# A change to a kernel

A Trainium2 kernel in raw Bass. Each change is traced through the code before it is run; then its result is given, and at the end why.

## The inputs

From the reference program:

~~~python
kernel_name = 'mk_recurrent_d1_jaxref_r4_5c8bf4'
~~~

The reference program's inputs, by name, type and shape:

~~~text
L0_attn_x: float32 [8, 512, 256]
L0_attn_W1q: float32 [256, 256]
L0_attn_b1q: float32 [256]
L0_attn_W2q: float32 [256, 256]
L0_attn_b2q: float32 [256]
L0_attn_W1k: float32 [256, 256]
L0_attn_b1k: float32 [256]
L0_attn_W2k: float32 [256, 256]
L0_attn_b2k: float32 [256]
L0_attn_W1v: float32 [256, 256]
L0_attn_b1v: float32 [256]
L0_attn_W2v: float32 [256, 256]
L0_attn_b2v: float32 [256]
L0_attn_ln_w: float32 [256]
L0_attn_ln_b: float32 [256]
L0_ffn_W1: float32 [1024, 256]
L0_ffn_b1: float32 [1024]
L0_ffn_W2: float32 [256, 1024]
L0_ffn_b2: float32 [256]
~~~

## The kernel

This version passes the check below.

~~~python
import concourse.bass as bass
from concourse import mybir
from contextlib import ExitStack
FP32 = mybir.dt.float32
FP32R = mybir.dt.float32r
ALU = mybir.AluOpType
ACT = mybir.ActivationFunctionType
P = 128
B, T, C = 8, 512, 256
F = 4 * C
TT = T // P
CK = C // P
FT = F // P
EPS = 1e-5
INV_SCALE = 1.0 / float((C * T) ** 0.5)
FULL = (("hi", "hi"), ("lo", "hi"), ("hi", "lo"))
AT_L1, AT_K, AT_V, AT_F1, AT_D, AT_S, AT_Y0, AT_Y1, AT_O, AT_Y2 = 0, 6, 8, 10, 18, 19, 23, 24, 25, 29
FILLS, BANKS = 32, 8
AT_NONE = (30, 31)
ORDER = (2, 3, 0, 1, 4, 5)
AT_X0, AT_X1 = 2, 30
S_COLS = [T - j * P for j in range(TT)]
S_AT = [sum(S_COLS[:j]) for j in range(TT)]
COL_B1, COL_B2, COL_F1 = 0, 6, 10
ROW_B2V, ROW_F2, ROW_LNW, ROW_LNB = range(4)
WARM_UP = 9
def gated_block(nc, x, x_t, x_norm_rows, w_qkv, w1t, w2t, cols, rows, out):
    ctx = ExitStack()
    with ctx:
        def sb(name, shape, dt=FP32):
            return ctx.enter_context(nc.sbuf_tensor(name, shape, dt))
        def sem(name):
            return ctx.enter_context(nc.semaphore(name))
        ident = sb("ident", [P, P])
        ones = sb("ones", [P, P])
        ones_r = sb("ones_r", [P, P], FP32R)
        causal = sb("causal", [P, P])
        neg_half = sb("neg_half", [P, TT])
        col = sb("col", [P, 18])
        row = sb("row", [P, 4, C])
        z_bias = sb("z_bias", [P, CK])
        d_weight = sb("d_weight", [P, CK])
        d_const = sb("d_const", [P, 1])
        w = {"hi": sb("w_hi", [P, 5, CK, C], FP32R), "lo": sb("w_lo", [P, 5, CK, C], FP32R)}
        w1q = sb("w1q", [P, CK, F], FP32R)
        w2q = sb("w2q", [P, FT, C], FP32R)
        x_all = sb("x_all", [P, B, TT, C])
        xn = sb("xn", [P, TT, C])
        y = sb("y", [P, TT, C])
        gw = sb("gw", [P, TT, C])
        v32 = sb("v32", [P, TT, C])
        v = {"hi": sb("v_hi", [P, TT, C], FP32R), "lo": sb("v_lo", [P, TT, C], FP32R)}
        abs_sum = sb("abs_sum", [P, 2])
        thr = sb("thr", [P, 2])
        neg_thr = sb("neg_thr", [P, 2])
        x_stats = sb("x_stats", [P, TT, 6])
        x_part = sb("x_part", [P, 4, TT])
        x_norm = sb("x_norm", [P, 2, TT])
        x_mean, x_rstd = x_norm[:, 0], x_norm[:, 1]
        x_var = sb("x_var", [P, TT])
        small = sb("small", [P, 48])
        eps, v_shift, o_ms = small[:, 0:1], small[:, 8:8 + CK + 1], small[:, 16:16 + TT]
        o_var = sb("o_var", [P, TT])
        o_rstd = sb("o_rstd", [P, TT])
        xT32 = y[:].rearrange("p t c -> p (t c)").rearrange("p (k t) -> p k t", k=CK)
        x_norm_all = xn[:].rearrange("p t c -> p (t c)")
        x_mean_all, x_rstd_all = (x_norm_all.rearrange("q (p n t) -> q n t p", n=2, t=TT)[:, n] for n in range(2))
        xT = {"hi": sb("xT_hi", [P, CK, T], FP32R), "lo": sb("xT_lo", [P, CK, T], FP32R)}
        raw_qkv = sb("raw_qkv", [P, 6, CK, C])
        g_both = sb("g", [P, 2, 6, T], FP32R)
        g = {"hi": g_both[:, 0], "lo": g_both[:, 1]}
        r = {"hi": sb("r_hi", [P, FT, T], FP32R), "lo": sb("r_lo", [P, FT, T], FP32R)}
        z = {"hi": sb("z_hi", [P, CK, T], FP32R), "lo": sb("z_lo", [P, CK, T], FP32R)}
        e32 = sb("e32", [P, T])
        e = {"hi": sb("e_hi", [P, T], FP32R), "lo": sb("e_lo", [P, T], FP32R)}
        s32 = sb("s32", [P, sum(S_COLS)])
        s = {"hi": sb("s_hi", [P, sum(S_COLS)], FP32R), "lo": sb("s_lo", [P, sum(S_COLS)], FP32R)}
        d = sb("d", [P, TT])
        w2q_raw = sb("w2q_raw", [P, CK, C + 1])
        o_square = sb("o_square", [P, TT, C])
        bank = [ctx.enter_context(nc.psum_tensor(f"bank{n}", [P, T], FP32)) for n in range(BANKS)]
        GAMMA = (bank[3][:, 0:1], bank[3][:, 1:2])
        FOLD = (bank[6], bank[7])
        FOLD_Z, FOLD_D = bank[5][:, 0:CK], bank[5][:, CK:CK + 1]
        RAW1, RAW2 = B - 4, B - 2
        raw1 = x_all[:, RAW1:RAW1 + 2].rearrange("p a t c -> p (a t c)").rearrange("p (k f) -> p k f", k=CK)
        raw2 = x_all[:, RAW2:RAW2 + 2].rearrange("p a t c -> p (a t c)").rearrange("p (f c) -> p f c", f=FT)
        flags = s32[:]
        FQ = 5
        less = gw[:, 0:FT - FQ]
        abs_out = r["lo"][:, 0:4].rearrange("p a t -> p (a t)")
        x0_loaded = [sem(f"x0_loaded{h}") for h in range(2)]
        x_loaded, cols_loaded, rows_loaded = sem("x_loaded"), sem("cols_loaded"), sem("rows_loaded")
        qkv_loaded = [sem(f"qkv_loaded{n}") for n in range(6)]
        raw1_loaded, raw2_loaded = sem("raw1_loaded"), sem("raw2_loaded")
        ident_zero, consts_made, causal_filled = sem("ident_zero"), sem("consts_made"), sem("causal_filled")
        ones_rounded = sem("ones_rounded")
        w_hi_made, w_split, w2v_hi_made, w2v_split = (
            sem("w_hi_made"), sem("w_split"), sem("w2v_hi_made"), sem("w2v_split"))
        folded, biases_folded, fold_hi_made, fold_read = sem("folded"), sem("biases_folded"), sem("fold_hi_made"), sem("fold_read")
        abs1_summed, abs2_summed, gamma_summed, thr_made = sem("abs1_summed"), sem("abs2_summed"), sem("gamma_summed"), sem("thr_made")
        gelu_loaded = sem("gelu_loaded")
        flags_made, w1_quantized, w2_quantized = sem("flags_made"), sem("w1_quantized"), sem("w2_quantized")
        x_stats_made, x_var_made, x_rstd_made, xn_made = (
            sem("x_stats_made"), sem("x_var_made"), sem("x_rstd_made"), sem("xn_made"))
        x0_stats_made, x0_var_made, x0_rstd_made = (
            [sem(f"{n}{h}") for h in range(2)] for n in ("x0_stats_made", "x0_var_made", "x0_rstd_made"))
        b2q_beside, wq_hi_made, wq_split, wv_hi_made, wv_split, bias_read, xn1_made = (
            sem("b2q_beside"), sem("wq_hi_made"), sem("wq_split"), sem("wv_hi_made"), sem("wv_split"),
            sem("bias_read"), sem("xn1_made"))
        less_made, more_made, w2_rest_quantized = sem("less_made"), sem("more_made"), sem("w2_rest_quantized")
        xT_summed, l1_summed, f1_summed, z_summed, d_summed, v_summed, y_summed, s_summed, o_summed = (
            sem(n) for n in ("xT_summed", "l1_summed", "f1_summed", "z_summed", "d_summed", "v_summed", "y_summed",
                             "s_summed", "o_summed"))
        l1_whole, f1_whole = sem("l1_whole"), sem("f1_whole")
        d_read, v_read, y_read, s_read, o_read = (
            sem(n) for n in ("d_read", "v_read", "y_read", "s_read", "o_read"))
        xT_loaded, x_norm_stored, x_norm_loaded = sem("xT_loaded"), sem("x_norm_stored"), sem("x_norm_loaded")
        xT_centred, xT_normalised = sem("xT_centred"), sem("xT_normalised")
        xT_hi_made, xT_split = sem("xT_hi_made"), sem("xT_split")
        g_split, r_split = sem("g_split"), sem("r_split")
        e_half, e_made, e_hi_made, e_split = sem("e_half"), sem("e_made"), sem("e_hi_made"), sem("e_split")
        z_hi_made, z_split = sem("z_hi_made"), sem("z_split")
        v_hi_made, v_split = sem("v_hi_made"), sem("v_split")
        s_hi_made, s_split, s_part_made = sem("s_hi_made"), sem("s_split"), sem("s_part_made")
        silu_made, s_made, s_gated = sem("silu_made"), sem("s_made"), sem("s_gated")
        v_shift_made, v_centred = sem("v_shift_made"), sem("v_centred")
        o_ms_made, o_var_made, o_rstd_made = sem("o_ms_made"), sem("o_var_made"), sem("o_rstd_made")
        out_made, stored = sem("out_made"), sem("stored")
        STAGES = ((AT_L1, 6, g_split, 6, 0), (AT_K, 2, z_split, 2, 0), (AT_V, 2, v_read, 2, 0),
                  (AT_D, 1, d_read, TT, TT - 1), (AT_F1, FT, r_split, FT, 0), (AT_S, TT, s_read, TT, 0),
                  (AT_Y0, 1, y_read, 3, 0), (AT_Y1, 1, y_read, 3, 1), (AT_O, TT, o_read, TT, 0),
                  (AT_Y2, 1, y_read, 3, 2))
        def reading_of(at):
            if at in AT_NONE:
                at -= BANKS
            for first, fills, read, per_batch, before in STAGES:
                if first <= at < first + fills:
                    return read, per_batch, before + at - first + 1
        block = ctx.enter_context(nc.Block())
        @block.sync
        def _(sp):
            def load_x(b):
                sp.dma_start(x_all[:, b], x[b].rearrange("(t p) c -> p t c", p=P)).then_inc(x_loaded, 16)
            def load_square(n):
                sp.dma_start(raw_qkv[:, n], w_qkv[n].rearrange("(k p) c -> p k c", p=P)).then_inc(qkv_loaded[n], 16)
            sp.dma_start(x_all[:, 0, 0:2], x[0, 0:2 * P].rearrange("(t p) c -> p t c", p=P)).then_inc(x0_loaded[0], 16)
            sp.dma_start(w2q_raw[:, :, 0:C], w_qkv[3].rearrange("(k p) c -> p k c", p=P)).then_inc(qkv_loaded[3], 16)
            load_square(1)
            load_square(4)
            load_square(0)
            load_x(1)
            load_square(2)
            load_square(5)
            sp.dma_start(raw1, w1t.rearrange("(k p) f -> p k f", p=P)).then_inc(raw1_loaded, 16)
            sp.dma_start(raw2, w2t.rearrange("(f p) c -> p f c", p=P)).then_inc(raw2_loaded, 16)
            def load_xT(b):
                sp.dma_start(xT32, x_t[b].rearrange("(k p) t -> p k t", p=P)).then_inc(xT_loaded, 16)
            def spread_x_norm(b):
                sp.wait_ge(x_rstd_made, b)
                sp.dma_start(x_norm_rows[b], x_norm[:]).then_inc(x_norm_stored, 16)
                sp.wait_ge(x_norm_stored, 16 * b - 16)
                sp.dma_start(x_norm_all, x_norm_rows[b].rearrange("(o p) n t -> o (p n t)", o=1).broadcast_to((P, 2 * T))
                             ).then_inc(x_norm_loaded, 16)
            for b in range(2, RAW1):
                sp.wait_ge(x_loaded, 16 * b - 16)
                load_x(b)
            sp.wait_ge(w1_quantized, 2)
            sp.wait_ge(w2_quantized, 1)
            sp.wait_ge(w2_rest_quantized, 1)
            with sp.Fori(RAW1, B) as b:
                sp.wait_ge(x_loaded, 16 * b - 16)
                load_x(b)
            def store(b, t, tiles, ready):
                sp.wait_ge(out_made, ready)
                sp.dma_start(out[b, t * P:(t + tiles) * P].rearrange("(t p) c -> p t c", p=P),
                             x_all[:, b, t:t + tiles]).then_inc(stored, 16)
            sp.wait_ge(xT_summed, 2 * CK)
            with sp.Fori(1, B - 1) as i:
                store(i - 1, 0, 2, 2 * i - 1)
                store(i - 1, 2, 2, 2 * i)
                load_xT(i + 1)
                spread_x_norm(i + 1)
            store(B - 2, 0, 2, 2 * B - 3)
            store(B - 2, 2, 2, 2 * B - 2)
            store(B - 1, 0, 2, 2 * B - 1)
            store(B - 1, 2, 1, 2 * B)
            sp.wait_ge(stored, 16 * (2 * B + 1))
        @block.gpsimd
        def _(pool):
            nc.gpsimd.memset(ident[:], 0.0).then_inc(ident_zero, 1)
            nc.gpsimd.memset(neg_half[:], -0.5).then_inc(consts_made, 1)
            nc.gpsimd.memset(eps, EPS).then_inc(consts_made, 1)
            pool.wait_ge(ident_zero, 1)
            nc.gpsimd.affine_select(out=ident[:], in_=ident[:], compare_op=ALU.not_equal, fill=1.0, base=0,
                                    pattern=[[-1, P]], channel_multiplier=1).then_inc(consts_made, 1)
            nc.gpsimd.memset(ones[:], 1.0).then_inc(consts_made, 1)
            nc.gpsimd.memset(causal[:], INV_SCALE).then_inc(causal_filled, 1)
            pool.wait_ge(causal_filled, 1)
            nc.gpsimd.affine_select(out=causal[:], in_=causal[:], compare_op=ALU.is_ge, fill=0.0, base=0,
                                    pattern=[[1, P]], channel_multiplier=-1).then_inc(consts_made, 1)
            def x_rstd_of(b):
                pool.wait_ge(x_var_made, b)
                nc.gpsimd.tensor_tensor(x_rstd, x_var[:], neg_half[:], ALU.pow).then_inc(x_rstd_made, 1)
            pool.wait_ge(consts_made, 5)
            for h in range(2):
                half = slice(2 * h, 2 * h + 2)
                pool.wait_ge(x0_var_made[h], 1)
                nc.gpsimd.tensor_tensor(x_rstd[:, half], x_var[:, half], neg_half[:, half],
                                        ALU.pow).then_inc(x0_rstd_made[h], 1)
            pool.wait_ge(xn_made, TT)
            pool.wait_ge(qkv_loaded[0], 16)
            nc.gpsimd.tensor_copy(w["hi"][:, 0], raw_qkv[:, 0]).then_inc(wq_hi_made, 1)
            pool.wait_ge(wq_hi_made, 1)
            nc.gpsimd.tensor_tensor(w["lo"][:, 0], raw_qkv[:, 0], w["hi"][:, 0].bitcast(FP32),
                                    ALU.subtract).then_inc(wq_split, 1)
            pool.wait_ge(qkv_loaded[2], 16)
            nc.gpsimd.tensor_copy(w["hi"][:, 2], raw_qkv[:, 2]).then_inc(wv_hi_made, 1)
            pool.wait_ge(wv_hi_made, 1)
            nc.gpsimd.tensor_tensor(w["lo"][:, 2], raw_qkv[:, 2], w["hi"][:, 2].bitcast(FP32),
                                    ALU.subtract).then_inc(wv_split, 1)
            x_rstd_of(1)
            pool.wait_ge(x_rstd_made, 1)
            pool.wait_ge(xT_summed, CK)
            for t in range(TT):
                nc.gpsimd.tensor_scalar(xn[:, t], x_all[:, 1, t], x_mean[:, t:t + 1], x_rstd[:, t:t + 1],
                                        ALU.subtract, ALU.mult).then_inc(xn1_made, 1)
            pool.wait_ge(v_shift_made, CK + 1)
            for k in range(CK):
                nc.gpsimd.tensor_scalar(raw_qkv[:, 5, k], raw_qkv[:, 5, k], v_shift[:, k:k + 1], None,
                                        ALU.add).then_inc(v_centred, 1)
            nc.gpsimd.tensor_scalar(row[:, ROW_B2V], row[:, ROW_B2V], v_shift[:, CK:CK + 1], None,
                                    ALU.add).then_inc(v_centred, 1)
            pool.wait_ge(v_centred, CK + 1)
            nc.gpsimd.tensor_copy(w["hi"][:, 4], raw_qkv[:, 5]).then_inc(w2v_hi_made, 1)
            pool.wait_ge(w2v_hi_made, 1)
            nc.gpsimd.tensor_tensor(w["lo"][:, 4], raw_qkv[:, 5], w["hi"][:, 4].bitcast(FP32),
                                    ALU.subtract).then_inc(w2v_split, 1)
            def quantise_rest():
                rest = slice(FQ, FT)
                pool.wait_ge(thr_made, 4)
                nc.gpsimd.tensor_scalar(less, raw2[:, rest], neg_thr[:, 1:2], None, ALU.is_lt).then_inc(less_made, 1)
                nc.gpsimd.tensor_scalar(w2q[:, rest], raw2[:, rest], thr[:, 1:2], None, ALU.is_gt).then_inc(more_made, 1)
                pool.wait_ge(less_made, 1)
                pool.wait_ge(more_made, 1)
                nc.gpsimd.tensor_tensor(w2q[:, rest], w2q[:, rest].bitcast(FP32), less,
                                        ALU.subtract).then_inc(w2_rest_quantized, 1)
            def xT_centre(k):
                half = xT32[:, k].rearrange("q (t p) -> q t p", t=TT)
                nc.gpsimd.tensor_tensor(half, half, x_mean_all, ALU.subtract).then_inc(xT_centred, 1)
            def xT_scale(b, k):
                half = xT32[:, k].rearrange("q (t p) -> q t p", t=TT)
                pool.wait_ge(xT_centred, CK * (b - 2) + k + 1)
                nc.gpsimd.tensor_tensor(half, half, x_rstd_all, ALU.mult).then_inc(xT_normalised, 1)
            def batch(i, first=False, second_last=False, last=False):
                if first:
                    pool.wait_ge(w1_quantized, 2)
                    quantise_rest()
                    pool.wait_ge(w2_quantized, 1)
                elif not last:
                    pool.wait_ge(xT_loaded, 16 * i)
                    pool.wait_ge(x_norm_loaded, 16 * i)
                    for k in range(CK):
                        xT_centre(k)
                        xT_scale(i + 1, k)
                if not first:
                    pool.wait_ge(v_read, 2 * i + 2)
                    nc.gpsimd.tensor_tensor(v["hi"][:].rearrange("p t c -> p (t c)"), v32[:].rearrange("p t c -> p (t c)"),
                                            ones[:, 0:1].broadcast_to((P, TT * C)), ALU.mult).then_inc(v_hi_made, 1)
                pool.wait_ge(v_hi_made, i + 1)
                nc.gpsimd.tensor_tensor(v["lo"][:], v32[:], v["hi"][:].bitcast(FP32),
                                        ALU.subtract).then_inc(v_split, 1)
                def o_rstd_of(h):
                    half = slice(2 * h, 2 * h + 2)
                    pool.wait_ge(o_var_made, 2 * i + h + 1)
                    nc.gpsimd.tensor_tensor(o_rstd[:, half], o_var[:, half], neg_half[:, half],
                                            ALU.pow).then_inc(o_rstd_made, 1)
                def offset(h):
                    half = slice(2 * h, 2 * h + 2)
                    pool.wait_ge(o_read, 4 * i + 2 * h + 2)
                    nc.gpsimd.tensor_tensor(gw[:, half], gw[:, half], row[:, ROW_LNB:ROW_LNB + 1].broadcast_to((P, 2, C)),
                                            ALU.add).then_inc(s_made, 1)
                o_rstd_of(0)
                o_rstd_of(1)
                if not last:
                    offset(0)
                    offset(1)
                    if not second_last:
                        x_rstd_of(i + 2)
            pool.wait_ge(rows_loaded, 16)
            batch(0, first=True)
            with pool.Fori(1, B - 2) as i:
                batch(i)
            batch(B - 2, second_last=True)
            batch(B - 1, last=True)
        @block.scalar
        def _(act):
            act.dma_start(x_all[:, 0, 2:4], x[0, 2 * P:T].rearrange("(t p) c -> p t c", p=P)).then_inc(x0_loaded[1], 16)
            act.dma_start(col[:], cols).then_inc(cols_loaded, 16)
            act.wait_ge(consts_made, 5)
            nc.scalar.activation(v_shift[:, 0:1], eps, ACT.Gelu).then_inc(gelu_loaded, 1)
            nc.scalar.copy(ones_r[:], ones[:]).then_inc(ones_rounded, 1)
            act.wait_ge(cols_loaded, 16)
            nc.scalar.copy(w2q_raw[:, :, C], col[:, COL_B2:COL_B2 + CK]).then_inc(b2q_beside, 1)
            def weight_hi(n, raw):
                act.wait_ge(qkv_loaded[raw], 16)
                nc.scalar.copy(w["hi"][:, n], raw_qkv[:, raw]).then_inc(w_hi_made, 1)
            def abs_sum2():
                act.wait_ge(raw2_loaded, 16)
                nc.scalar.activation(abs_out, raw2.rearrange("p a b -> p (a b)"), ACT.Abs,
                                     accum_out=abs_sum[:, 1:2]).then_inc(abs2_summed, 1)
            def v_shifts():
                act.wait_ge(qkv_loaded[5], 16)
                act.wait_ge(rows_loaded, 16)
                act.wait_ge(gelu_loaded, 1)
                for k, src in enumerate([raw_qkv[:, 5, 0], raw_qkv[:, 5, 1], row[:, ROW_B2V]]):
                    nc.scalar.activation(o_square[:, k], src, ACT.Identity, scale=-1.0 / C,
                                         accum_out=v_shift[:, k:k + 1]).then_inc(v_shift_made, 1)
            def xT_hi(b):
                act.wait_ge(f1_summed, 8 * b)
                for k in range(CK):
                    act.wait_ge(xT_normalised, CK * (b - 2) + k + 1)
                    nc.scalar.copy(xT["hi"][:, k], xT32[:, k]).then_inc(xT_hi_made, 1)
            weight_hi(1, 1)
            act.dma_start(row[:], rows.rearrange("(o r) c -> o r c", o=1).broadcast_to((P, 4, C))).then_inc(rows_loaded, 16)
            for k in range(CK):
                act.wait_ge(xT_summed, k + 1)
                nc.scalar.copy(xT["hi"][:, k], bank[AT_X0 + k][:]).then_inc(xT_hi_made, 1)
            def fold_hi(n):
                act.wait_ge(folded, n + 1)
                nc.scalar.copy(w["hi"][:, 3, n], FOLD[n][:, 0:C]).then_inc(fold_hi_made, 1)
            def batch(i, first=False, last=False):
                for p, m in enumerate(ORDER):
                    act.wait_ge(l1_summed, 6 * i + p + 1)
                    b1 = col[:, COL_B1 + m:COL_B1 + m + 1]
                    pre = bank[(AT_L1 + p) % BANKS]
                    nc.scalar.activation(g["hi"][:, m], pre[:], ACT.Gelu, bias=b1)
                    nc.scalar.activation(pre[:], pre[:], ACT.Gelu, bias=b1).then_inc(l1_whole, 1)
                    if first and p < CK:
                        fold_hi(p)
                    if first and p == 1:
                        v_shifts()
                if first:
                    abs_sum2()
                    act.wait_ge(bias_read, 1)
                for k in range(CK):
                    act.wait_ge(z_summed, 2 * i + k + 1)
                    nc.scalar.activation(z["hi"][:, k], bank[(AT_K + k) % BANKS][:], ACT.Identity,
                                         bias=z_bias[:, k:k + 1]).then_inc(z_hi_made, 1)
                for f in range(FT):
                    act.wait_ge(f1_summed, 8 * i + f + 1)
                    if first and f == 0:
                        act.wait_ge(abs2_summed, 1)
                    b1 = col[:, COL_F1 + f:COL_F1 + f + 1]
                    pre = bank[(AT_F1 + f) % BANKS]
                    nc.scalar.activation(r["hi"][:, f], pre[:], ACT.Relu, bias=b1)
                    nc.scalar.activation(pre[:], pre[:], ACT.Relu, bias=b1).then_inc(f1_whole, 1)
                if first:
                    act.wait_ge(v_read, 2)
                    nc.scalar.copy(v["hi"][:], v32[:]).then_inc(v_hi_made, 1)
                for j in range(TT):
                    act.wait_ge(s_read, 4 * i + j + 1)
                    at = slice(S_AT[j], S_AT[j] + S_COLS[j])
                    nc.scalar.copy(s["hi"][:, at], s32[:, at]).then_inc(s_hi_made, 1)
                if not (first or last):
                    xT_hi(i + 1)
                if first:
                    act.wait_ge(v_shift_made, CK + 1)
                else:
                    act.wait_ge(o_ms_made, 4 * i)
                    act.wait_ge(o_rstd_made, 2 * i)
                def squares(h):
                    half = slice(2 * h, 2 * h + 2)
                    for t in (2 * h, 2 * h + 1):
                        act.wait_ge(o_summed, 4 * i + t + 1)
                        nc.scalar.activation(o_square[:, t], bank[(AT_O + t) % BANKS][:, 0:C], ACT.Square, scale=C ** -0.5,
                                             accum_out=o_ms[:, t:t + 1]).then_inc(o_ms_made, 1)
                    act.wait_ge(o_ms_made, 4 * i + 2 * h + 2)
                    nc.scalar.activation(o_var[:, half], o_ms[:, half], ACT.Identity, bias=eps).then_inc(o_var_made, 1)
                def silu(t, tiles, ready):
                    act.wait_ge(y_read, ready)
                    nc.scalar.activation(y[:, t:t + tiles], y[:, t:t + tiles], ACT.Silu).then_inc(silu_made, 1)
                squares(0)
                silu(0, 2, 3 * i + 1)
                squares(1)
                if first:
                    for k in range(CK):
                        act.wait_ge(xT_summed, CK + k + 1)
                        nc.scalar.copy(xT["hi"][:, k], bank[(AT_X1 + k) % BANKS][:]).then_inc(xT_hi_made, 1)
                if not last:
                    silu(2, 2, 3 * i + 3)
                else:
                    silu(2, 1, 3 * i + 2)
                    silu(3, 1, 3 * i + 3)
            batch(0, first=True)
            with act.Fori(1, B - 1) as i:
                batch(i)
            batch(B - 1, last=True)
            act.wait_ge(out_made, 2 * B + 1)
            act.dma_start(out[B - 1, 3 * P:T], x_all[:, B - 1, 3]).then_inc(stored, 16)
        @block.vector
        def _(dve):
            STEPS = TT + 5
            def aggregate(stats, part, mean, var, steps, ready, made, tiles=slice(0, TT)):
                even_mean, even_sq, odd_mean, odd_sq = (stats[:, tiles, n] for n in (1, 2, 4, 5))
                part, mean, var = part[:, :, tiles], mean[:, tiles], var[:, tiles]
                dve.wait_ge(steps, ready)
                nc.vector.tensor_tensor(part[:, 0], even_mean, odd_mean, ALU.add).then_inc(steps, 1)
                nc.vector.tensor_tensor(part[:, 1], even_mean, odd_mean, ALU.subtract).then_inc(steps, 1)
                nc.vector.scalar_tensor_tensor(part[:, 2], even_sq, C * EPS, odd_sq, ALU.add, ALU.add).then_inc(steps, 1)
                dve.wait_ge(steps, ready + 3)
                nc.vector.tensor_scalar(mean, part[:, 0], 0.5, None, ALU.mult).then_inc(steps, 1)
                nc.vector.scalar_tensor_tensor(part[:, 3], part[:, 1], 0.25, part[:, 1], ALU.mult, ALU.mult).then_inc(steps, 1)
                dve.wait_ge(steps, ready + 5)
                nc.vector.scalar_tensor_tensor(var, part[:, 2], 1.0 / C, part[:, 3], ALU.mult, ALU.add).then_inc(made, 1)
            def x_statistics(b, second=False):
                dve.wait_ge(x_loaded, 16 * b)
                if not second:
                    dve.wait_ge(xn1_made, TT)
                    dve.wait_ge(x_norm_stored, 16 * b - 32)
                for t in range(TT):
                    nc.vector.bn_stats(x_stats[:, t], x_all[:, b, t]).then_inc(x_stats_made, 1)
                aggregate(x_stats, x_part, x_mean, x_var, x_stats_made, STEPS * (b - 1) + TT, x_var_made)
            def x_statistics0():
                for h in range(2):
                    dve.wait_ge(x0_loaded[h], 16)
                    for t in (2 * h, 2 * h + 1):
                        nc.vector.bn_stats(x_stats[:, t], x_all[:, 0, t]).then_inc(x0_stats_made[h], 1)
                    aggregate(x_stats, x_part, x_mean, x_var, x0_stats_made[h], 2, x0_var_made[h],
                              slice(2 * h, 2 * h + 2))
            def x_normalise0():
                for h in range(2):
                    dve.wait_ge(x0_rstd_made[h], 1)
                    for t in (2 * h, 2 * h + 1):
                        nc.vector.tensor_scalar(xn[:, t], x_all[:, 0, t], x_mean[:, t:t + 1], x_rstd[:, t:t + 1],
                                                ALU.subtract, ALU.mult).then_inc(xn_made, 1)
            def xT_lo(b, src):
                for k in range(CK):
                    dve.wait_ge(xT_hi_made, 2 * b + k + 1)
                    nc.vector.tensor_tensor(xT["lo"][:, k], src[k], xT["hi"][:, k].bitcast(FP32),
                                            ALU.subtract).then_inc(xT_split, 1)
            def thresholds(n):
                dve.wait_ge(gamma_summed, n + 1)
                nc.vector.tensor_scalar(thr[:, n:n + 1], GAMMA[n], 0.5 / (C * F), 0.5 * EPS,
                                        ALU.mult, ALU.add).then_inc(thr_made, 1)
                nc.vector.tensor_scalar(neg_thr[:, n:n + 1], GAMMA[n], -0.5 / (C * F), -0.5 * EPS,
                                        ALU.mult, ALU.add).then_inc(thr_made, 1)
            def quantise(raw, quant, n, scratch, done, flagged):
                nc.vector.tensor_scalar(scratch, raw, neg_thr[:, n:n + 1], None, ALU.is_lt).then_inc(flags_made, 1)
                dve.wait_ge(flags_made, flagged)
                nc.vector.scalar_tensor_tensor(quant, raw, thr[:, n:n + 1], scratch,
                                               ALU.is_gt, ALU.subtract).then_inc(done, 1)
            def quantise1(h):
                part = slice(h * (F // 2), (h + 1) * (F // 2))
                quantise(raw1[:, :, part], w1q[:, :, part], 0, flags[:, 0:F].rearrange("p (k f) -> p k f", k=CK),
                         w1_quantized, h + 1)
            def quantise2():
                dve.wait_ge(thr_made, 4)
                dve.wait_ge(w1_quantized, 2)
                quantise(raw2[:, 0:FQ], w2q[:, 0:FQ], 1, flags.rearrange("p (f c) -> p f c", c=C),
                         w2_quantized, 3)
            def split_weight(n, ready):
                dve.wait_ge(w_hi_made, ready)
                nc.vector.tensor_tensor(w["lo"][:, n], raw_qkv[:, n], w["hi"][:, n].bitcast(FP32),
                                        ALU.subtract).then_inc(w_split, 1)
            def fold_lo(n):
                dve.wait_ge(fold_hi_made, n + 1)
                nc.vector.tensor_tensor(w["lo"][:, 3, n], FOLD[n][:, 0:C], w["hi"][:, 3, n].bitcast(FP32),
                                        ALU.subtract).then_inc(fold_read, 1)
                nc.vector.tensor_copy(d_weight[:, n:n + 1], FOLD[n][:, C:C + 1]).then_inc(fold_read, 1)
            x_statistics0()
            x_normalise0()
            split_weight(1, 1)
            xT_lo(0, [bank[AT_X0 + k][:] for k in range(CK)])
            dve.wait_ge(biases_folded, 1)
            nc.vector.tensor_copy(z_bias[:], FOLD_Z)
            nc.vector.tensor_copy(d_const[:], FOLD_D).then_inc(bias_read, 1)
            x_statistics(1, second=True)
            dve.wait_ge(rows_loaded, 16)
            dve.wait_ge(cols_loaded, 16)
            def batch(i, first=False, second_last=False, last=False):
                def g_lo(p):
                    m = ORDER[p]
                    dve.wait_ge(l1_whole, 6 * i + p + 1)
                    nc.vector.tensor_tensor(g["lo"][:, m], bank[(AT_L1 + p) % BANKS][:], g["hi"][:, m].bitcast(FP32),
                                            ALU.subtract).then_inc(g_split, 1)
                dve.wait_ge(l1_whole, 6 * i + 1)
                if first:
                    fold_lo(0)
                    dve.wait_ge(fold_read, CK)
                nc.vector.tensor_scalar(e32[:], bank[AT_L1 % BANKS][:], d_weight[:, 0:1], None,
                                        ALU.mult).then_inc(e_half, 1)
                g_lo(0)
                dve.wait_ge(l1_whole, 6 * i + 2)
                dve.wait_ge(e_half, i + 1)
                if first:
                    fold_lo(1)
                    dve.wait_ge(fold_read, 2 * CK)
                nc.vector.scalar_tensor_tensor(e32[:], bank[(AT_L1 + 1) % BANKS][:], d_weight[:, 1:2], e32[:],
                                               ALU.mult, ALU.add).then_inc(e_made, 1)
                g_lo(1)
                if first:
                    dve.wait_ge(raw1_loaded, 16)
                    nc.vector.tensor_reduce(abs_sum[:, 0:1], raw1.rearrange("p a b -> p (a b)"), mybir.AxisListType.X,
                                            ALU.add, apply_absolute_value=True).then_inc(abs1_summed, 1)
                g_lo(2)
                g_lo(3)
                g_lo(4)
                g_lo(5)
                dve.wait_ge(e_made, i + 1)
                nc.vector.tensor_copy(e["hi"][:], e32[:]).then_inc(e_hi_made, 1)
                dve.wait_ge(e_hi_made, i + 1)
                nc.vector.tensor_tensor(e["lo"][:], e32[:], e["hi"][:].bitcast(FP32), ALU.subtract).then_inc(e_split, 1)
                if first:
                    thresholds(0)
                    dve.wait_ge(thr_made, 2)
                    quantise1(0)
                for k in range(CK):
                    dve.wait_ge(z_hi_made, 2 * i + k + 1)
                    nc.vector.scalar_tensor_tensor(z["lo"][:, k], bank[(AT_K + k) % BANKS][:], z_bias[:, k:k + 1],
                                                   z["hi"][:, k].bitcast(FP32), ALU.add, ALU.subtract).then_inc(z_split, 1)
                if first:
                    thresholds(1)
                    dve.wait_ge(w1_quantized, 1)
                    quantise1(1)
                    dve.wait_ge(w1_quantized, 2)
                for n in range(2):
                    dve.wait_ge(v_summed, 2 * i + n + 1)
                    if first and n == 0:
                        dve.wait_ge(v_centred, CK + 1)
                    nc.vector.tensor_tensor(v32[:, 2 * n:2 * n + 2],
                                            bank[(AT_V + n) % BANKS][:].rearrange("p (t c) -> p t c", t=2),
                                            row[:, ROW_B2V:ROW_B2V + 1].broadcast_to((P, 2, C)),
                                            ALU.add).then_inc(v_read, 1)
                def s_scale(j):
                    dve.wait_ge(s_summed, 4 * i + j + 1)
                    src = bank[(AT_S + j) % BANKS]
                    if j == TT - 1:
                        at = slice(S_AT[j], S_AT[j] + P)
                        nc.vector.tensor_scalar(s32[:, at], src[:, P:2 * P], d[:, j:j + 1], None, ALU.add).then_inc(s_part_made, 1)
                        dve.wait_ge(s_part_made, 2 * i + 1)
                        nc.vector.tensor_tensor(s32[:, at], s32[:, at], src[:, 0:P], ALU.add).then_inc(s_part_made, 1)
                        dve.wait_ge(s_part_made, 2 * i + 2)
                        nc.vector.tensor_tensor(s32[:, at], s32[:, at], causal[:], ALU.mult).then_inc(s_read, 1)
                        return
                    last_op = nc.vector.scalar_tensor_tensor(s32[:, S_AT[j]:S_AT[j] + P], src[:, 0:P], d[:, j:j + 1],
                                                             causal[:], ALU.add, ALU.mult)
                    if S_COLS[j] > P:
                        last_op = nc.vector.tensor_scalar(s32[:, S_AT[j] + P:S_AT[j] + S_COLS[j]], src[:, P:S_COLS[j]],
                                                          d[:, j:j + 1], INV_SCALE, ALU.add, ALU.mult)
                    last_op.then_inc(s_read, 1)
                def s_lo(j):
                    dve.wait_ge(s_hi_made, 4 * i + j + 1)
                    at = slice(S_AT[j], S_AT[j] + S_COLS[j])
                    nc.vector.tensor_tensor(s["lo"][:, at], s32[:, at], s["hi"][:, at].bitcast(FP32),
                                            ALU.subtract).then_inc(s_split, 1)
                def r_lo(f):
                    dve.wait_ge(f1_whole, 8 * i + f + 1)
                    nc.vector.tensor_tensor(r["lo"][:, f], bank[(AT_F1 + f) % BANKS][:], r["hi"][:, f].bitcast(FP32),
                                            ALU.subtract).then_inc(r_split, 1)
                for f in range(FT):
                    r_lo(f)
                if first:
                    quantise2()
                    dve.wait_ge(w2_quantized, 1)
                dve.wait_ge(d_summed, i + 1)
                for t in range(TT):
                    at = slice(t * P, (t + 1) * P)
                    nc.vector.scalar_tensor_tensor(e32[:, at], bank[AT_D % BANKS][:, at], d_const[:, 0:1],
                                                   ident[:], ALU.add, ALU.mult, accum_out=d[:, t:t + 1]).then_inc(d_read, 1)
                dve.wait_ge(d_read, 4 * i + 4)
                s_scale(0)
                for j in range(1, TT):
                    s_scale(j)
                    s_lo(j - 1)
                s_lo(TT - 1)
                def o_scale(h):
                    dve.wait_ge(o_rstd_made, 2 * i + h + 1)
                    for t in (2 * h, 2 * h + 1):
                        nc.vector.scalar_tensor_tensor(gw[:, t], bank[(AT_O + t) % BANKS][:, 0:C], o_rstd[:, t:t + 1],
                                                       row[:, ROW_LNW], ALU.mult, ALU.mult).then_inc(o_read, 1)
                def y_bias(at, t, tiles, ready):
                    dve.wait_ge(y_summed, ready)
                    nc.vector.tensor_tensor(y[:, t:t + tiles],
                                            bank[at % BANKS][:, 0:tiles * C].rearrange("p (t c) -> p t c", t=tiles),
                                            row[:, ROW_F2:ROW_F2 + 1].broadcast_to((P, tiles, C)),
                                            ALU.add).then_inc(y_read, 1)
                def finish(t, tiles, n):
                    part = slice(t, t + tiles)
                    dve.wait_ge(s_made, 2 * i + (1 if t == 0 else 2))
                    dve.wait_ge(silu_made, 2 * i + n)
                    nc.vector.tensor_tensor(gw[:, part], gw[:, part], y[:, part], ALU.mult).then_inc(s_gated, 1)
                    dve.wait_ge(s_gated, 2 * i + n)
                    nc.vector.tensor_tensor(x_all[:, i, part], x_all[:, i, part], gw[:, part],
                                            ALU.add).then_inc(out_made, 1)
                if not last:
                    if not first:
                        xT_lo(i + 1, [xT32[:, k] for k in range(CK)])
                        dve.wait_ge(xT_split, 2 * i + 4)
                    y_bias(AT_Y0, 0, 2, 3 * i + 1)
                    y_bias(AT_Y1, 2, 1, 3 * i + 2)
                    if not second_last:
                        x_statistics(i + 2)
                    o_scale(0)
                    if first:
                        xT_lo(1, [bank[(AT_X1 + k) % BANKS][:] for k in range(CK)])
                    y_bias(AT_Y2, 3, 1, 3 * i + 3)
                    o_scale(1)
                    finish(0, 2, 1)
                    finish(2, 2, 2)
                else:
                    def offset(h):
                        half = slice(2 * h, 2 * h + 2)
                        dve.wait_ge(o_read, 4 * i + 2 * h + 2)
                        nc.vector.tensor_tensor(gw[:, half], gw[:, half],
                                                row[:, ROW_LNB:ROW_LNB + 1].broadcast_to((P, 2, C)),
                                                ALU.add).then_inc(s_made, 1)
                    y_bias(AT_Y0, 0, 2, 3 * i + 1)
                    o_scale(0)
                    offset(0)
                    finish(0, 2, 1)
                    y_bias(AT_Y1, 2, 1, 3 * i + 2)
                    o_scale(1)
                    offset(1)
                    y_bias(AT_Y2, 3, 1, 3 * i + 3)
                    finish(2, 1, 2)
                    finish(3, 1, 3)
            batch(0, first=True)
            with dve.Fori(1, B - 2) as i:
                batch(i)
            batch(B - 2, second_last=True)
            batch(B - 1, last=True)
        @block.tensor
        def _(pe):
            def claim(i, at, first=False):
                read, per_batch, count = reading_of((at - BANKS) % FILLS)
                if at >= BANKS:
                    pe.wait_ge(read, per_batch * i + count)
                elif not first:
                    pe.wait_ge(read, per_batch * (i - 1) + count)
                return bank[at % BANKS]
            def transpose_x(made, at):
                for t in range(TT):
                    pe.wait_ge(made, t + 1)
                    for k in range(CK):
                        last = nc.tensor.transpose(bank[(at + k) % BANKS][:, t * P:(t + 1) * P],
                                                   xn[:, t, k * P:(k + 1) * P], ident[:])
                        if t == TT - 1:
                            last.then_inc(xT_summed, 1)
            pe.wait_ge(consts_made, 5)
            for _ in range(WARM_UP):
                nc.tensor.matmul(bank[7][:, 0:P], ones[:], ident[:], start=True, stop=True)
            def split_product(dst, pairs, before_low=None):
                for n, (a, b) in enumerate(pairs):
                    if before_low and n == len(pairs) - CK:
                        pe.wait_ge(*before_low)
                    last = nc.tensor.matmul(dst, a, b, start=(n == 0), stop=(n == len(pairs) - 1))
                return last
            w2qT, w2kT = w2q_raw, raw_qkv[:, 4]
            b2q, b2k = col[:, COL_B2:COL_B2 + CK], col[:, COL_B2 + CK:COL_B2 + 2 * CK]
            def fold_weights(n):
                split_product(FOLD[n][:, 0:C + 1], [(w2kT[:, k, n * P:(n + 1) * P], w2qT[:, k])
                                                    for k in range(CK)]).then_inc(folded, 1)
            def fold_biases():
                for n in range(CK):
                    split_product(FOLD_Z[:, n:n + 1], [(w2qT[:, k, n * P:(n + 1) * P], b2k[:, k:k + 1])
                                                       for k in range(CK)])
                split_product(FOLD_D, [(b2q[:, k:k + 1].broadcast_to((P, P)), b2k[:, k:k + 1])
                                       for k in range(CK)]).then_inc(biases_folded, 1)
            def sum_partitions(n, summed):
                pe.wait_ge(summed, 1)
                nc.tensor.matmul(GAMMA[n], ones[:], abs_sum[:, n:n + 1], start=True, stop=True).then_inc(gamma_summed, 1)
            def ffn_out(i, at, tiles):
                dst = claim(i, at)
                for n, t in enumerate(tiles):
                    last = split_product(dst[:, n * C:(n + 1) * C],
                                         [(r[part][:, f, t * P:(t + 1) * P], w2q[:, f])
                                          for part in ("lo", "hi") for f in range(FT)])
                last.then_inc(y_summed, 1)
            def batch(i, first=False, last=False):
                pe.wait_ge(xT_hi_made, 2 * i + 2)
                for p, m in enumerate(ORDER):
                    if first and p == 1:
                        pe.wait_ge(qkv_loaded[4], 16)
                        pe.wait_ge(b2q_beside, 1)
                    if first and p in (1, 2):
                        fold_weights(p - 1)
                    if first and p % 2 == 0:
                        pe.wait_ge(*((w_split, 1), (wq_split, 1), (wv_split, 1))[p // 2])
                    if first and p == 5:
                        pe.wait_ge(bias_read, 1)
                    dst = claim(i, AT_L1 + p, first)
                    h = slice((m % 2) * P, (m % 2 + 1) * P)
                    split_product(dst[:], [(w[a][:, m // 2, k, h], xT[b][:, k])
                                           for a, b in FULL for k in range(CK)],
                                  (xT_split, 2 * i + 2) if p == 0 else None).then_inc(l1_summed, 1)
                if first:
                    pe.wait_ge(fold_read, 2 * CK)
                pe.wait_ge(g_split, 6 * i + 2)
                for n in range(CK):
                    dst = claim(i, AT_K + n, first)
                    h = slice(n * P, (n + 1) * P)
                    split_product(dst[:], [(w[a][:, 3, k, h], g[b][:, 2 + k])
                                           for a, b in FULL for k in range(CK)]).then_inc(z_summed, 1)
                pe.wait_ge(g_split, 6 * i + 6)
                if first:
                    sum_partitions(0, abs1_summed)
                    pe.wait_ge(w2v_split, 1)
                for n in range(2):
                    dst = claim(i, AT_V + n)
                    for t in (2 * n, 2 * n + 1):
                        done = split_product(dst[:, (t % 2) * C:(t % 2 + 1) * C],
                                             [(g[a][:, 4 + k, t * P:(t + 1) * P], w[b][:, 4, k])
                                              for a, b in FULL for k in range(CK)])
                    done.then_inc(v_summed, 1)
                if first:
                    pe.wait_ge(thr_made, 2)
                    sum_partitions(1, abs2_summed)
                for f in range(FT):
                    if first and f == 1:
                        pe.wait_ge(thr_made, 4)
                    if first and f % (FT // 2) == 0:
                        pe.wait_ge(w1_quantized, 2 * f // FT + 1)
                    dst = claim(i, AT_F1 + f)
                    split_product(dst[:], [(w1q[:, k, f * P:(f + 1) * P], xT[part][:, k])
                                           for part in ("lo", "hi") for k in range(CK)]).then_inc(f1_summed, 1)
                if first:
                    pe.wait_ge(ones_rounded, 1)
                pe.wait_ge(e_split, i + 1)
                split_product(claim(i, AT_D)[:], [(ones_r[:], e[part][:]) for part in ("lo", "hi")]).then_inc(d_summed, 1)
                pe.wait_ge(z_split, 2 * i + 2)
                for j in range(TT - 1):
                    dst = claim(i, AT_S + j)
                    split_product(dst[:, 0:S_COLS[j]], [(z[a][:, k, j * P:(j + 1) * P], g[b][:, k, j * P:T])
                                                        for a, b in FULL for k in range(CK)]).then_inc(s_summed, 1)
                dst = claim(i, AT_S + TT - 1)
                tail = slice(T - P, T)
                both = [g_both[:, :, k, tail] for k in range(CK)]
                sums = dst[:, 0:2 * P].rearrange("p (a t) -> p a t", a=2)
                nc.tensor.matmul(sums, z["hi"][:, 0, tail], both[0], start=True, stop=False)
                for k in range(CK):
                    nc.tensor.matmul(dst[:, 0:P], z["lo"][:, k, tail], g["hi"][:, k, tail], start=False, stop=False)
                nc.tensor.matmul(sums, z["hi"][:, 1, tail], both[1], start=False, stop=True).then_inc(s_summed, 1)
                def weighted_sums():
                    pe.wait_ge(v_split, i + 1)
                    for t in range(TT):
                        pe.wait_ge(s_split, 4 * i + t + 1)
                        dst = claim(i, AT_O + t)
                        split_product(dst[:, 0:C], [(s[a][:, S_AT[j] + (t - j) * P:S_AT[j] + (t - j + 1) * P], v[b][:, j])
                                                    for a, b in FULL for j in range(t + 1)]).then_inc(o_summed, 1)
                pe.wait_ge(r_split, 8 * i + 8)
                if first:
                    pe.wait_ge(w2_quantized, 1)
                    pe.wait_ge(w2_rest_quantized, 1)
                ffn_out(i, AT_Y0, (0, 1))
                if last:
                    weighted_sums()
                ffn_out(i, AT_Y1, (2,))
                if not last:
                    weighted_sums()
                if first:
                    pe.wait_ge(s_read, TT)
                    pe.wait_ge(y_read, 1)
                    transpose_x(xn1_made, AT_X1)
                ffn_out(i, AT_Y2, (3,))
            pe.wait_ge(qkv_loaded[3], 16)
            pe.wait_ge(cols_loaded, 16)
            fold_biases()
            transpose_x(xn_made, AT_X0)
            batch(0, first=True)
            with pe.Fori(1, B - 1) as i:
                batch(i)
            batch(B - 1, last=True)
def kernel(**inputs):
    import numpy as np
    import concourse.bacc as bacc
    from concourse.bass_utils import run_bass_kernel_spmd
    def by_partition(name):
        return np.asarray(inputs[name]).reshape(-1, P).T
    arrays = {"x": np.ascontiguousarray(inputs["L0_attn_x"]),
              "x_t": np.ascontiguousarray(np.swapaxes(inputs["L0_attn_x"], 1, 2))}
    for name in ("W1q", "W1k", "W1v", "W2v"):
        arrays[name] = np.ascontiguousarray(inputs["L0_attn_" + name])
    for name in ("W2q", "W2k"):
        arrays[name] = np.ascontiguousarray(np.asarray(inputs["L0_attn_" + name]).T)
    arrays["w1t"] = np.ascontiguousarray(np.asarray(inputs["L0_ffn_W1"]).T)
    arrays["w2t"] = np.ascontiguousarray(np.asarray(inputs["L0_ffn_W2"]).T)
    arrays["cols"] = np.ascontiguousarray(np.concatenate(
        [by_partition(n) for n in ("L0_attn_b1q", "L0_attn_b1k", "L0_attn_b1v", "L0_attn_b2q", "L0_attn_b2k",
                                   "L0_ffn_b1")], axis=1))
    arrays["rows"] = np.ascontiguousarray(np.stack(
        [np.asarray(inputs[n]) for n in ("L0_attn_b2v", "L0_ffn_b2", "L0_attn_ln_w", "L0_attn_ln_b")]))
    nc = bacc.Bacc("TRN2", target_bir_lowering=False, num_devices=1, dynamic_dma_scratch_size=1024)
    aps = {n: nc.dram_tensor(f"in_{n}", a.shape, FP32, kind="ExternalInput").ap() for n, a in arrays.items()}
    out = nc.dram_tensor("out", (B, T, C), FP32, kind="ExternalOutput").ap()
    x_norm_rows = nc.dram_tensor("x_norm_rows", (B, P, 2, TT), FP32, kind="Internal").ap()
    gated_block(nc, aps["x"], aps["x_t"], x_norm_rows, [aps[n] for n in ("W1q", "W1k", "W1v", "W2q", "W2k", "W2v")],
                aps["w1t"], aps["w2t"], aps["cols"], aps["rows"], out)
    result = run_bass_kernel_spmd(nc, [{f"in_{n}": a for n, a in arrays.items()}], core_ids=[0])
    return result.results[0]["out"]
~~~

## The check

Each version is built for the chip and then run in the instruction-level simulator with its race detector on. The run must end, and the outputs must be finite and agree with the reference within bounds. A version can fail by a data race, a semaphore race, a deadlock, NaN or inf, wrong values, a read of memory that it has not written, or a refusal by the build. The simulator fills memory that was never written with NaN and refuses most reads of bytes that still belong to an earlier tile.

## Change 1, to the kernel above

~~~diff
--- before.py
+++ after.py
@@ -122,7 +122,8 @@
         e_half, e_made, e_hi_made, e_split = sem("e_half"), sem("e_made"), sem("e_hi_made"), sem("e_split")
         z_hi_made, z_split = sem("z_hi_made"), sem("z_split")
         v_hi_made, v_split = sem("v_hi_made"), sem("v_split")
-        s_hi_made, s_split, s_part_made = sem("s_hi_made"), sem("s_split"), sem("s_part_made")
+        s_hi_made, s_split, s_part_copied, s_part_made = (
+            sem("s_hi_made"), sem("s_split"), sem("s_part_copied"), sem("s_part_made"))
         silu_made, s_made, s_gated = sem("silu_made"), sem("s_made"), sem("s_gated")
         v_shift_made, v_centred = sem("v_shift_made"), sem("v_centred")
         o_ms_made, o_var_made, o_rstd_made = sem("o_ms_made"), sem("o_var_made"), sem("o_rstd_made")
@@ -358,6 +359,11 @@
                 if first:
                     act.wait_ge(v_read, 2)
                     nc.scalar.copy(v["hi"][:], v32[:]).then_inc(v_hi_made, 1)
+                act.wait_ge(s_summed, 4 * i + 4)
+                if not first:
+                    act.wait_ge(s_split, 4 * i)
+                nc.scalar.copy(s32[:, S_AT[TT - 1]:S_AT[TT - 1] + P],
+                               bank[(AT_S + TT - 1) % BANKS][:, P:2 * P]).then_inc(s_part_copied, 1)
                 for j in range(TT):
                     act.wait_ge(s_read, 4 * i + j + 1)
                     at = slice(S_AT[j], S_AT[j] + S_COLS[j])
@@ -537,10 +543,10 @@
                     src = bank[(AT_S + j) % BANKS]
                     if j == TT - 1:
                         at = slice(S_AT[j], S_AT[j] + P)
-                        nc.vector.tensor_scalar(s32[:, at], src[:, P:2 * P], d[:, j:j + 1], None, ALU.add).then_inc(s_part_made, 1)
-                        dve.wait_ge(s_part_made, 2 * i + 1)
-                        nc.vector.tensor_tensor(s32[:, at], s32[:, at], src[:, 0:P], ALU.add).then_inc(s_part_made, 1)
-                        dve.wait_ge(s_part_made, 2 * i + 2)
+                        dve.wait_ge(s_part_copied, i + 1)
+                        nc.vector.scalar_tensor_tensor(s32[:, at], src[:, 0:P], d[:, j:j + 1], s32[:, at],
+                                                       ALU.add, ALU.add).then_inc(s_part_made, 1)
+                        dve.wait_ge(s_part_made, i + 1)
                         nc.vector.tensor_tensor(s32[:, at], s32[:, at], causal[:], ALU.mult).then_inc(s_read, 1)
                         return
                     last_op = nc.vector.scalar_tensor_tensor(s32[:, S_AT[j]:S_AT[j] + P], src[:, 0:P], d[:, j:j + 1],
~~~

### Trace

1. The diff, in order.
 - Hunk 1 adds one semaphore, `s_part_copied`, and keeps `s_part_made`.
 - Hunk 2 (scalar engine) adds `wait_ge(s_summed, 4 * i + 4)`, then `wait_ge(s_split, 4 * i)` unless `first`, then a copy of columns 128:256 of `bank[(AT_S + 3) % 8]` into `s32[:, S_AT[3]:S_AT[3] + P]`, incrementing `s_part_copied`.
 - Hunk 3 (vector engine) replaces two instructions of `s_scale(3)` with one `scalar_tensor_tensor` over PSUM `src[:, 0:P]`, scalar `d[:, 3:4]` and `s32[:, at]`. The waits become `s_part_copied` at i + 1 and `s_part_made` at i + 1.

2. Indices. `S_COLS` is 512, 384, 256, 128, so `S_AT` is 0, 512, 896, 1152 and `s32` has 1280 columns. The new copy writes columns 1152:1280. `AT_S + 3` is 22, so the bank is 6. Everything is in bounds, and the copied columns are the second half of `sums`, which the PE writes at `dst[:, 0:2 * P]`.

3. Is bank 6 written before the copy reads it? The last S product is `nc.tensor.matmul(sums, z["hi"][:, 1, tail], both[1], ...)` with `then_inc(s_summed, 1)`, the fourth increment of the batch. In batch 0 the wait is for 4, in batch 3 for 16, in batch 7 for 32. Each batch adds exactly four. The read follows its writer.

4. Can bank 6 be refilled, or touched by another engine, during the copy? The next fill in batch 0 is `transpose_x(xn1_made, AT_X1)`, with `AT_X1` = 30, behind `pe.wait_ge(s_read, TT)`. In later batches K fill 6 of batch i + 1 claims `(6 - 8) % 32` = 30, which `reading_of` maps to 22: `s_read` at 4i + 4. The fourth `s_read` comes after the vector engine has waited on `s_part_copied`, so it covers the scalar read too. The vector engine's own read of bank 6 waits for `s_part_copied` at i + 1. Before that, its `r_lo(4)` on fill 14 (same bank) is covered by the PE's claim of fill 22, `r_split` at 8i + 5. The PSUM page of the Trainium skill says two engines in one bank and quadrant at once collide; here their accesses are ordered.

5. Operands. The scalar engine may read PSUM and write SBUF in fp32. The new vector instruction has one PSUM tensor (`src`), one SBUF tensor (`s32`) and an SBUF pointer scalar, all starting at partition 0. The limit of one PSUM tensor input holds. Output and second input are the same region, element for element. `d` is complete because of `dve.wait_ge(d_read, 4 * i + 4)`.

6. Arithmetic and counts. Before: (hi·lo column + d) + column 0 part, times `causal`. After: (column 0 part + d) + copied part, times `causal`. The sum is the same up to rounding. `s_part_made` now rises once per batch; waits at 1, 2, ..., 8 match. `s_part_copied` rises once per batch likewise. The following multiplication waits for `s_part_made`, so the same-engine read after write is held.

7. Does the new scalar wait close a cycle? The scalar engine now needs all four S products before any `s["hi"]` copy. The PE's S claims 19..22 read 11..14, so they need `r_split` at 8i + 2 through 8i + 5, plus `e_split` and `z_split`. The scalar engine feeds those through `l1_whole`, `f1_whole` and `z_hi_made`, all earlier in its stream. `v_hi_made` in batch 0 also precedes. The PE does not wait on `s_read`, `s_hi_made` or `s_split` before the fourth product. No cycle.

8. Reuse of `s32[1152:1280]` in later batches. For batch 1 the last readers of batch 0 are the scalar `s["hi"]` copy and the vector `s_lo(3)`. The scalar engine waits for `s_split` at 4, which `s_lo(3)` of batch 0 raises after waiting for `s_hi_made` at 4. For batch 4 it is 16, for batch 7 it is 28. The vector writes of batch i - 1 come before these. The steady state is ordered.

9. Batch 0 has no `s_split` wait. Is there any earlier user of those bytes? `flags = s32[:]`. `quantise1` uses `flags[:, 0:F]`, columns 0:1024, which do not reach 1152. `quantise2` uses `flags.rearrange("p (f c) -> p f c", c=C)`, all 1280 columns, five groups of 256. Its first instruction writes columns 1152:1280 with `is_lt` flags, and its second reads them as `scratch` for `w2q[:, 0:FQ]`. So the question is whether the new copy of batch 0 is ordered against `quantise2`.

10. The vector stream in batch 0 is `r_lo(0)`..`r_lo(7)`, then `quantise2()`, then `dve.wait_ge(w2_quantized, 1)`, then `dve.wait_ge(d_summed, 1)`, then `s_scale`. The scalar stream before the copy is F1 for f = 0..7 (`f1_summed` up to 8), `v_read` at 2, the `v["hi"]` copy, then `s_summed` at 4. None of these waits on `w2_quantized` or the third `flags_made`.

11. Does `s_summed` at 4 carry that order through the PE? What the PE has waited for from the vector engine by then: `thr_made` 4, `w1_quantized` 2, `v_read` 2, `e_split` 1, `z_split` 2, and `r_split` up to 5 from claim(22). All are raised at or before `r_lo(4)`. `pe.wait_ge(r_split, 8 * i + 8)` and `pe.wait_ge(w2_quantized, 1)` stand after the S products. The gpsimd engine's `w2_quantized` wait is not passed to the scalar engine either. So nothing brings the completion of `quantise2` to the copy.

12. Is the opposite order given, the copy before `quantise2`? The vector engine waits on `s_part_copied` only inside `s_scale(3)`, later than `quantise2`. So neither direction exists. If the copy lands first, the flags overwrite the partial S sums; if it lands between the two, the quantised weights of group 4 are wrong. In the kernel before the change, every non-flag write to `s32` was a vector instruction behind `dve.wait_ge(w2_quantized, 1)`, and the scalar reads followed `s_read`; the moved write lost that.

13. Weighing. Operands, counts, PSUM order and later batches close. The fault left is in batch 0: the scalar write of `s32[:, 1152:1280]` against `quantise2`'s write and read of the same bytes, unordered on every schedule, whatever the actual timing. Wrong values would be only a consequence on some timings. The forecast is a data race found in SBUF during the first batch.

Verdict before the run: it fails with a data race (chance of passing: 4 in 100).

### Result

The version failed with a data race.

~~~text
RaceCondition: Single-core race (core 0)
WRITE(s32) without proper synchronization with prior op WRITE(s32) which is DVE instruction #71, but this WRITE is only synchronized with DVE instructions through #67.
Prior Instruction I-776 : DVE TensorScalarPtr wait:S[w1_quantized]>=2 out=[dt.float32@s32_set:[[1280, 128], [1, 1280]]] in=[dt.float32@x_all_set+6144:[[8192, 128], [1, 1280]], dt.float32@neg_thr_set+1:[[2, 128], [1, 1]]] op0=AluOpType.is_lt reverse0=False op1=AluOpType.bypass reverse1=False apply_transpose=False is_tensor_scalar_addr=False is_scalar_tensor_tensor=False is_tensor_tensor_scan=False negate_second_output=False  update:S[flags_made]++1
Current Instruction I-384 : ACT TensorCopy wait:S[s_summed]>=4 out=[dt.float32@s32_set+1152:[[1280, 128], [1, 128]]] in=[dt.float32@bank6_set+128:[[512, 128], [1, 128]]]  update:S[s_part_copied]++1
~~~

## Trying a fix

Steps 9 to 12 found it: current I-384 is the scalar copy, prior I-776 is `quantise2`'s `is_lt` write, DVE #71; counting back, #67 is `r_lo(4)`, step 11's `r_split` 5. Batch 0 needs a scalar wait on `w2_quantized`, raised after both flag accesses.

~~~diff
--- before.py
+++ after.py
@@ -363,4 +363,6 @@
                 if not first:
                     act.wait_ge(s_split, 4 * i)
+                else:
+                    act.wait_ge(w2_quantized, 1)
                 nc.scalar.copy(s32[:, S_AT[TT - 1]:S_AT[TT - 1] + P],
                                bank[(AT_S + TT - 1) % BANKS][:, P:2 * P]).then_inc(s_part_copied, 1)
~~~

`w2_quantized` rises when the second instruction of `quantise2` ends, and that one waits for `flags_made` 3, so the copy follows both the flag write and its read. The new risk is a deadlock, but `quantise2` needs only `f1_whole` up to 8, `thr_made` 4 and `w1_quantized` 2, all supplied earlier. Later batches keep `s_split`, and bank 6 stays ordered through `s_part_copied`. A pass is likely, short of an unseen second fault. Chance of passing: 94 in 100.

The patched version passed the check.

The run confirms that the `w2_quantized` wait closes the race without deadlock; it was not run on a chip. The patch cures the fault and gives up only the freedom of batch 0's copy to start before `quantise2` has ended, which was never safe. The forecast's "needs only" is false: `quantise2` also follows the earlier vector waits, such as `v_centred` and `v_summed`, none of which depends on the copy. No other place needs mending.

## Why change 1 failed

An access through an alias is an access to the same bytes: a write moved to another engine must still be ordered after every earlier use by an engine other than its new one, by a wait of its new engine that follows that use directly or through other engines. Before the change, vector program order and `dve.wait_ge(w2_quantized, 1)` protected these bytes. The Trainium skill's overview calls unsynchronized concurrent access to the same memory a real hazard, so a chip could go wrong too, depending on timing (not run).

The trace in hindsight. The forecast was right, by the real cause. Steps 9 to 12 decided it and hold. A count of the vector instructions from the start of the kernel bears out the conclusion of step 11: 62 precede `r_lo(0)`, so `r_lo(4)` is the 67th and the flag write the 71st. That step's list of the PE's waits is not complete: it leaves out `g_split`, `xT_split`, `fold_read` and others, all raised before `r_lo(4)`. Step 7's statement that the PE does not wait on `s_read` or `s_split` before the fourth product holds only for the same batch: K fill 6 of a later batch waits for `s_read` of the batch before, as step 4 says, and `weighted_sums` of that earlier batch has waited for its `s_split`. Recounted: `S_AT[3]` is 1152, bank 6 serves fills 6, 14, 22 and 30, and `flags` as 5 groups of 256 covers 1280 columns. The pass of the patched version supports steps 3 to 8 in the simulator: bank order, operands, counts and no deadlock from the new waits. The trace named no second fault, and the run showed none.

To carry over. When a write into a buffer moves to another engine, list every alias of that buffer, one-time scratch uses in the first batch included, find a wait on the new engine that is ordered after every earlier use, and see that every later use is ordered after the write.
